# A change to a kernel

A Trainium2 kernel in raw Bass. Each change is traced through the code before it is run; then its result is given, and at the end why.

## The inputs

From the reference program:

~~~python
kernel_name = 'mk_decoder_preln_d2_seqx_r4_e046d4'
~~~

The reference program's inputs, by name, type and shape:

~~~text
x: float32 [4, 512, 512]
ctx_1024: float32 [4, 512, 256]
L0_attn_wq: float32 [2048, 512]
L0_attn_wk: float32 [512, 512]
L0_attn_wv: float32 [512, 512]
L0_attn_wo: float32 [512, 2048]
L0_xattn_Wq: float32 [128, 256]
L0_xattn_bq: float32 [128]
L0_xattn_Wk: float32 [128, 256]
L0_xattn_bk: float32 [128]
L0_ffn_lut: float32 [16]
L0_ffn_gate_idx: int32 [1376, 512]
L0_ffn_up_idx: int32 [1376, 512]
L0_ffn_down_idx: int32 [512, 1376]
L1_attn_W_attn: float32 [512, 1536]
L1_attn_W_proj: float32 [512, 512]
L1_attn_lambda_q1: float32 [512]
L1_attn_lambda_k1: float32 [512]
L1_attn_lambda_q2: float32 [512]
L1_attn_lambda_k2: float32 [512]
L1_xattn_in_proj_w: float32 [512, 256]
L1_xattn_conv_w: float32 [512, 4]
L1_xattn_conv_b: float32 [512]
L1_xattn_x_proj_w: float32 [48, 512]
L1_xattn_dt_proj_w: float32 [512, 16]
L1_xattn_dt_proj_b: float32 [512]
L1_xattn_A_log: float32 [512, 16]
L1_xattn_D: float32 [512]
L1_ffn_factors: float32 [8, 512, 512]
L1_ffn_bias: float32 [512]
~~~

## The kernel

This version passes the check below. Parts that the changes do not touch are left out, as marked.

~~~python
import math
from contextlib import ExitStack
import numpy as np
import concourse.bass as bass
from concourse import mybir
ALU = mybir.AluOpType
ACT = mybir.ActivationFunctionType
AX_X = mybir.AxisListType.X
F32 = mybir.dt.float32
F32R = mybir.dt.float32r
BF16 = mybir.dt.bfloat16
I32 = mybir.dt.int32
P = 128
B, T, D = 4, 512, 512
TT = T // P
KD = D // P
# ... lines 17 to 19 left out
HEADS, KV, HD = 16, 4, 128
# ... lines 21 to 24 left out
INTER = 1376
OT = -(-INTER // P)
LUT = 16
DH, DHD = 16, 16
LAMBDA_INIT = 0.8 - 0.6 * math.exp(-0.3 * 0)
DI, DS, DC, DR = 512, 16, 4, 16
ET = DI // P
NQ = 4
NS = 2
RANK = 8
W_UP, W_DOWN = KD * INTER, 2 * KD * INTER
W_ALL = W_DOWN + OT * D
CHUNKS = 64
CH = W_ALL // CHUNKS
class Ring:
    def __init__(self, full, free, steps, last_steps=None):
        self.full, self.free = full, free
        self.place, self.per = self.deal(steps)
        self.last_place = self.place if last_steps is None else self.deal(last_steps)[0]
    def deal(self, steps):
        per, place = [0] * len(self.full), {}
# ... lines 46 to 53 left out
    def at(self, step, i):
        b, nth = self.placed(step, i)
        return b, i * self.per[b] + nth + 1
    def wait_free(self, eng, i, out=None, consumed=()):
        need = {}
        if out is not None:
            b, nth = self.placed(out, i)
            need[b] = nth
        for step in consumed:
            b, nth = self.placed(step, i)
            need[b] = max(need.get(b, 0), nth + 1)
        for b, count in need.items():
            eng.wait_ge(self.free[b], i * self.per[b] + count + 1)
class Core:
    def __init__(self, nc):
        self.nc, self.taken = nc, []
    def sem(self, name):
        self.taken.append(self.nc.alloc_semaphore(name=name))
        return self.taken[-1]
    def sems(self, name, n):
        return [self.sem(f"{name}{k}") for k in range(n)]
# ... lines 75 to 80 left out
        self.ident = sb("ident", [P, P], F32)
        self.ident_bf = sb("ident_bf", [P, P], BF16)
        self.mask_bf = sb("mask_bf", [P, 2, 2 * P], BF16)
        self.minus_half = sb("minus_half", [P, TT], F32)
        self.ones = sb("ones", [P, P], F32)
class Norm:
    def __init__(self, core, sb, tag):
# ... lines 88 to 91 left out
        self.xn_ready = core.sem(f"{tag}_ln_xn")
# ... lines 93 to 96 left out
        self.xn = sb(f"{tag}_xn", [P, TT, D], F32)
def start_at_one(eng, *sems):
    for sem in sems:
        eng.sem_inc(sem, 1)
def wait_apart(eng, sem, value, waited):
    eng.wait_ge(sem, value)
    eng.sem_inc(waited, 1)
def passes(eng, one_pass):
# ... lines 105 to 111 stand in the diff
    wait_apart(dve, norm.stats_done, i * 2 + 1, norm.waited)
    for tt in range(TT):
        last = nc.vector.bn_aggr(norm.mean_var[:, tt, :], norm.stats[:, tt, :])
    last.then_inc(norm.stats_done, 1)
# ... lines 116 to 126 stand in the diff
        .then_inc(norm.rstd_ready, 1)
def norm_tensor(nc, pe, norm, ident, ring, banks, i, in_pass=None, tiles=range(KD)):
    pe.wait_ge(norm.xn_ready, (i + 1) * TT)
    for k in tiles:
        b, turn = ring.at(("xn", k), i if in_pass is None else in_pass)
        pe.wait_ge(ring.free[b], turn)
        for tt in range(TT):
            mm = nc.tensor.transpose(banks[b][:, tt * P:(tt + 1) * P],
                                     norm.xn[:, tt, k * P:(k + 1) * P], ident[:])
        mm.then_inc(ring.full[b], 1)
def stage_setup(core, sb, dram, x, consts):
# ... lines 138 to 140 left out
    with nc.Block() as block:
        @block.sync
        def _(sp):
            sp.dma_start(consts.ident[:], dram["identity"]).then_inc(loaded, 16)
# ... lines 145 to 148 left out
        def _(dve):
# ... lines 150 to 154 left out
class Lookup:
    PER_PASS = CHUNKS // B
    STEPS = 5
    def __init__(self, core, sb, dram, scratch):
        self.nc, self.dram, self.scratch = core.nc, dram, scratch
# ... lines 160 to 167 left out
        self.idx_in = core.sems("f_idx_in", 2)
        self.step_done = core.sem("f_step")
        self.stored = core.sem("f_stored")
    def load_table(self, sp):
        sp.dma_start(self.lut[:], self.dram["lut"].bitcast(I32).rearrange("(o l) -> o l", o=1)
                     .broadcast_to([P, LUT])).then_inc(self.lut_in, 16)
    def step_value(self, i, n, steps):
        return (i * self.PER_PASS + n) * self.STEPS + steps + 1
    def sync(self, sp, i):
        def store(n):
            sp.wait_ge(self.step_done, self.step_value(i, n, self.STEPS))
            sp.dma_start(self.scratch["weights"][:, bass.ds(i * (self.PER_PASS * CH) + n * CH, CH)],
                         self.picks[:, 0, :]).then_inc(self.stored, 16)
# ... lines 181 to 226 left out
def stage_window_attention(core, sb, psum, dram, x, consts, scratch):
    nc = core.nc
    scale = 1.0 / math.sqrt(HD)
# ... lines 230 to 235 left out
    norm = Norm(core, sb, "a")
    xn_t = sb("a_xn_t", [P, KD, T], F32)
# ... lines 238 to 248 left out
    banks = [psum(f"a_bank{b}", [P, 512], F32) for b in range(4)]
# ... lines 250 to 254 left out
        order = []
# ... lines 256 to 265 left out
    ring = Ring(core.sems("a_full", 4), core.sems("a_free", 4), steps(True), steps(False))
# ... lines 267 to 341 left out
            def weigh(i, g, tt):
                ring.wait_free(pe, i, ("pv", g, tt),
                               consumed=[("turn", g, tt, prev) for prev in range(min(tt, 1) + 1)])
                b, _ = ring.at(("pv", g, tt), i)
                for prev in range(min(tt, 1) + 1):
                    mm = nc.tensor.matmul(banks[b][:], v[:, tt - prev, g * HD:(g + 1) * HD],
                                          prob_t[:, tt % 2, prev, :],
                                          start=(prev == 0), stop=(prev == min(tt, 1)))
                mm.then_inc(ring.full[b], 1)
# ... lines 351 to 424 left out
            def features(ring, i):
                for k in (1, 3):
                    take(("xn", k), i, xn_t[:, k, :], ring)
# ... lines 428 to 486 left out
            def features(ring, i):
                for k in (0, 2):
                    take(("xn", k), i, xn_t[:, k, :], ring)
# ... lines 490 to 573 left out
def stage_context(core, sb, psum, dram, x, consts, scratch):
# ... lines 575 to 578 left out
    stored = core.sem("b_stored")
# ... lines 580 to 585 left out
    norm = Norm(core, sb, "b")
    xn_t = sb("b_xn_t", [P, KD, T], F32)
# ... lines 588 to 595 left out
    NB = 4
    banks = [psum(f"b_bank{b}", [P, 512], F32) for b in range(NB)]
    xn_steps = [("xn", k) for k in range(KD)]
    turn_steps = [("turn", n) for n in range(TT)]
    ring = Ring(core.sems("b_full", NB), core.sems("b_free", NB),
                [("q",), ("k",)] + [("energy", m) for m in range(TT)] + xn_steps + turn_steps
                + [("out", tt) for tt in range(TT)])
# ... lines 603 to 618 left out
    delta = sb("m_delta", [P, ET, T], F32)
    delta_u = sb("m_delta_u", [P, ET, T], F32)
# ... lines 621 to 641 left out
    with nc.Block() as block:
# ... lines 643 to 682 left out
            def weigh(i, tt):
                ring.wait_free(pe, i, ("out", tt), consumed=xn_steps + turn_steps if tt == 0 else ())
                b, _ = ring.at(("out", tt), i)
                for n in range(TT):
                    mm = nc.tensor.matmul(banks[b][:], xn_t[:, n, tt * P:(tt + 1) * P], att_t[:, n, :],
                                          start=(n == 0), stop=(n == TT - 1))
                mm.then_inc(ring.full[b], 1)
# ... lines 690 to 773 left out
        def _(dve):
            def add(i, tts):
                for tt in tts:
                    b, turn = ring.at(("out", tt), i)
                    dve.wait_ge(ring.full[b], turn)
                    nc.vector.tensor_tensor(x[:, i, tt, :], banks[b][:], x[:, i, tt, :], ALU.add) \
                        .then_inc(ring.free[b], 1)
# ... lines 781 to 783 left out
            def one_pass(i, more):
# ... lines 785 to 797 left out
                for tap in range(DC):
                    for et in range(ET):
                        src = padded[:, et, tap:tap + T]
                        if tap == 0:
                            b, turn = m_ring.at(("x", et), i)
                            dve.wait_ge(m_ring.free[b], turn + 1)
                            ins = nc.vector.tensor_scalar(conv[:, et, :], src, cols[:, et, 0:1], None, ALU.mult)
                        else:
                            dve.wait_ge(conv_step, i * (ET * DC) + (tap - 1) * ET + et + 2)
                            ins = nc.vector.scalar_tensor_tensor(
# ... lines 808 to 825 left out
                for et in range(ET):
                    b, turn = m_ring.at(("dt", et), i)
                    dve.wait_ge(m_ring.free[b], turn + 1)
                    nc.vector.scalar_tensor_tensor(out=e[:, et, :], in0=dt[:, et, :], scalar=-1.0, in1=dt[:, et, :],
                                                   op0=ALU.mult, op1=ALU.min).then_inc(neg_abs, 1)
# ... lines 831 to 848 left out
        def _(pool):
            def one_pass(i, more):
                for m in range(TT):
                    wait_apart(pool, rsum_ready, i * TT + m + 1, waited)
                    nc.gpsimd.tensor_scalar(att[:, m, :], att[:, m, :], rsum[:, m:m + 1], 1.0,
                                            ALU.mult, ALU.mult).then_inc(att_ready, 1)
# ... lines 855 to 859 left out
                wait_apart(pool, stored, i * STORES + 1, waited)
                for et in range(ET):
                    wait_apart(pool, u_ready, i * ET + et + 2, waited)
                    nc.gpsimd.tensor_scalar(d_u[:, et, :], u[:, et, :], cols[:, et, DC + 2:DC + 3], 1.0,
                                            ALU.mult, ALU.mult).then_inc(d_u_ready, 1)
                for et in range(ET):
                    wait_apart(pool, e_ready, i * ET + et + 1, waited)
                    nc.gpsimd.tensor_scalar(one_e[:, et, :], e[:, et, :], 1.0, 1.0, ALU.mult, ALU.add) \
                        .then_inc(one_e_ready, 1)
                if more:
                    norm_gpsimd(nc, pool, norm, consts.minus_half, i + 1)
                for et in range(ET):
                    pool.wait_ge(delta_ready, i * ET + et + 1)
                    nc.gpsimd.tensor_tensor(delta_u[:, et, :], delta[:, et, :], u[:, et, :], ALU.mult) \
                        .then_inc(products, 1)
            norm_gpsimd(nc, pool, norm, consts.minus_half, 0)
            nc.gpsimd.memset(factor_sum[:], 0.0).then_inc(factor_added, 1)
# ... lines 877 to 1044 stand in the diff
            return a[:, 0:W_DOWN].rearrange("p (k o) -> p k o", o=INTER)[:, :, o * P:o * P + width[o]]
        down = slice(W_DOWN + o * D, W_DOWN + (o + 1) * D)
        eng.dma_start(columns(weights).bitcast(I32), columns(scratch["weights"])).then_inc(weights_in[o], 16)
        eng.dma_start(weights[:, down].bitcast(I32), scratch["weights"][:, down]).then_inc(weights_in[o], 16)
# ... lines 1049 to 1171 stand in the diff
    HG = P // E2
    GROUPS = DH // HG
    VD = D // DH
    w = sb("d_w", [P, KD, 3 * D], F32)
    wp = sb("d_wp", [P, KD, D], F32)
    lam_v = sb("d_lam_v", [P, 4, D], F32)
    lam_s = sb("d_lam_s", [P, 6], F32)
    rowsel = sb("d_rowsel", [P, 2], F32)
    coef = sb("d_coef", [P, 1], F32)
    norm = Norm(core, sb, "d")
    xn_t = sb("d_xn_t", [P, KD, T], F32)
    hi = sb("d_hi", [P, 2, T], F32R)
    lo = sb("d_lo", [P, 2, T], F32R)
# ... lines 1185 to 1192 left out
    banks = [psum(f"d_bank{b}", [P, 512], F32) for b in range(4)]
# ... lines 1194 to 1196 left out
    ROWS = HG * TT
# ... lines 1198 to 1201 left out
    def steps(more):
        order = []
# ... lines 1204 to 1213 left out
    ring = Ring(core.sems("d_full", 4), core.sems("d_free", 4), steps(True), steps(False))
    first = Ring(core.sems("d_first_full", 4), core.sems("d_first_free", 4),
                 xn_steps + [("q", 0), ("k", 0), ("q", 1), ("k", 1)] + v_steps
                 + rows_steps(0, 0, ROWS) + [("neg", 0)])
    w_in = core.sems("d_in_w", 4)
# ... lines 1219 to 1222 left out
    stacked = core.sems("d_stacked", 2)
    max_in = core.sem("d_max_in")
    prob_used = core.sem("d_prob_used")
    score_full = core.sems("d_score_full", 2)
# ... lines 1227 to 1231 left out
    FILLS = HG // 2 * TT
    with nc.Block() as block:
        @block.sync
        def _(sp):
# ... lines 1236 to 1239 left out
            for n in range(3):
                part = slice(n * D, (n + 1) * D)
# ... lines 1242 to 1253 left out
            def one_pass(i, more):
                for g in range(GROUPS):
                    if more or g + 2 < GROUPS:
                        stack(ring, i, (g + 2) % GROUPS)
# ... lines 1258 to 1261 left out
        def _(pe):
            start_at_one(pe, *exp_done, acc_free, *stacked, prob_used, acc_full, *ring.free, *first.free)
            def project(ring, in_pass, kind, g):
                b, turn = ring.at((kind, g), in_pass)
                pe.wait_ge(ring.free[b], turn)
                lo = "qk".index(kind) * D + g * P
                for k in range(KD):
                    mm = nc.tensor.matmul(banks[b][:], w[:, k, lo:lo + P], xn_t[:, k, :],
                                          start=(k == 0), stop=(k == KD - 1))
                mm.then_inc(ring.full[b], 1)
            def values(ring, in_pass, tt):
                b, turn = ring.at(("v", tt), in_pass)
                pe.wait_ge(ring.free[b], turn)
                for k in range(KD):
                    mm = nc.tensor.matmul(banks[b][:], xn_t[:, k, tt * P:(tt + 1) * P],
# ... lines 1277 to 1378 left out
            def features(ring, in_pass):
                for k in (1, 3):
                    b, turn = ring.at(("xn", k), in_pass)
                    act.wait_ge(ring.full[b], turn)
                    nc.scalar.copy(xn_t[:, k, :], banks[b][:]).then_inc(ring.free[b], 1)
# ... lines 1384 to 1441 left out
            def features(ring, in_pass):
                for k in (0, 2):
                    b, turn = ring.at(("xn", k), in_pass)
                    dve.wait_ge(ring.full[b], turn)
                    nc.vector.tensor_copy(xn_t[:, k, :], banks[b][:]).then_inc(ring.free[b], 1)
# ... lines 1447 to 1541 left out
            def one_pass(i, more):
                for g in range(GROUPS):
                    if more or g + 1 < GROUPS:
                        store_maxima(ring, i, (g + 1) % GROUPS)
                    if g == 0 and more:
                        norm_gpsimd(nc, pool, norm, consts.minus_half, i + 1)
# ... lines 1548 to 1550 left out
def stage_gate_and_mix(core, sb, psum, dram, x, consts, scratch):
# ... lines 1552 to 1556 left out
    y_in = core.sems("g_y_in", B)
    silu_done = core.sem("g_silu")
    gated = core.sem("g_gated")
    norm = Norm(core, sb, "r")
    factors = sb("r_factors", [P, KD, D], F32)
    bias = sb("r_bias", [P, D], F32)
    xn_t = sb("r_xn_t", [P, KD, T], F32)
# ... lines 1564 to 1566 left out
    stored = core.sem("r_stored")
    banks = [psum(f"r_bank{b}", [P, 512], F32) for b in range(8)]
# ... lines 1569 to 1571 left out
    ring = Ring(core.sems("r_full", 8), core.sems("r_free", 8), gate_steps + out_steps + xn_steps, out_steps)
    first = Ring(core.sems("r_first_full", 8), core.sems("r_first_free", 8), gate_steps + xn_steps)
    def passes(eng, one_pass):
        with eng.Fori(0, B - 2) as i:
            one_pass(i, True, True)
        one_pass(B - 2, True, False)
        one_pass(B - 1, False, False)
    with nc.Block() as block:
        @block.sync
        def _(sp):
            def one_pass(i, *_):
                for tt in range(TT):
                    b, turn = ring.at(("out", tt), i)
                    sp.wait_ge(ring.free[b], turn + 1)
                    sp.dma_start(dram["out"][i, tt * P:(tt + 1) * P, :], x[:, i, tt, :]).then_inc(stored, 16)
# ... lines 1587 to 1631 left out
            def features(ring, in_pass):
                for k in range(KD):
                    b, turn = ring.at(("xn", k), in_pass)
                    act.wait_ge(ring.full[b], turn)
                    nc.scalar.copy(xn_t[:, k, :], banks[b][:]).then_inc(ring.free[b], 1)
            def one_pass(i, more, more2):
                if more2:
                    silu(i + 2)
                if more:
                    features(ring, i)
# ... lines 1642 to 1646 left out
        def _(pool):
            def gate(ring, in_pass, i, before=True):
                if before:
                    for tt in range(TT):
                        b, turn = ring.at(("gate", tt), in_pass)
                        pool.wait_ge(ring.full[b], turn)
                for et in range(ET):
                    pool.wait_ge(silu_done, i * ET + et + 2)
                    nc.gpsimd.tensor_tensor(gy[:, et, :], y[:, i, et, :], z[:, et, :], ALU.mult).then_inc(gated, 1)
# ... lines 1656 to 1659 left out
            def one_pass(i, more, more2):
                if more:
                    norm_gpsimd(nc, pool, norm, consts.minus_half, i + 1)
                if more2:
                    norm_gpsimd(nc, pool, gate_norm, consts.minus_half, i + 2)
                    gate(ring, i, i + 2)
                if more:
                    add_bias(i + 1)
# ... lines 1668 to 1679 left out
        def _(dve):
# ... lines 1681 to 1693 left out
            def one_pass(i, more, more2):
# ... lines 1695 to 1700 left out
                for tt in range(TT):
# ... lines 1702 to 1704 left out
                    nc.vector.scalar_tensor_tensor(out=x[:, i, tt, :], in0=banks[b][:],
                                                   scalar=1.0 / math.sqrt(RANK), in1=x[:, i, tt, :],
                                                   op0=ALU.mult, op1=ALU.add).then_inc(ring.free[b], 1)
# ... lines 1708 to 1713 left out
def program(nc, dram):
    scratch = {
        "bc": nc.dram_tensor("scan_bc", [B, 2 * DS, T], F32, kind="Internal").ap(),
        "delta": nc.dram_tensor("scan_delta", [B, P, ET, T], F32, kind="Internal").ap(),
        "delta_u": nc.dram_tensor("scan_delta_u", [B, P, ET, T], F32, kind="Internal").ap(),
        "factor_sum": nc.dram_tensor("mix_factors", [P, KD, D], F32, kind="Internal").ap(),
        "weights": nc.dram_tensor("ffn_weights", [P, W_ALL], I32, kind="Internal").ap(),
        "y": nc.dram_tensor("scan_y", [B, P, ET, T], F32, kind="Internal").ap(),
    }
    with ExitStack() as whole:
        core = Core(nc)
# ... lines 1725 to 1727 left out
        sb, _ = keeper(whole)
        x = sb("x_res", [P, B, TT, D], F32)
        consts = Consts(sb)
        with ExitStack() as stage:
            sb, psum = keeper(stage)
# ... lines 1733 to 1738 left out
def laid_out(v):
    c = np.ascontiguousarray
    out = {
# ... lines 1742 to 1745 left out
        "x_bq": v["L0_xattn_bq"], "x_bk": v["L0_xattn_bk"],
        "lut": v["L0_ffn_lut"],
        "lq1": v["L1_attn_lambda_q1"], "lk1": v["L1_attn_lambda_k1"],
        "lq2": v["L1_attn_lambda_q2"], "lk2": v["L1_attn_lambda_k2"], "d_wp": v["L1_attn_W_proj"],
        "m_in_t": c(v["L1_xattn_in_proj_w"].T), "m_x_t": c(v["L1_xattn_x_proj_w"].T),
        "m_dt_t": c(v["L1_xattn_dt_proj_w"].T), "m_a_log": v["L1_xattn_A_log"],
# ... lines 1752 to 1757 stand in the diff
    down[:INTER] = v["L0_ffn_down_idx"].T
    out["idx"] = c(np.concatenate([tiles(v["L0_ffn_gate_idx"].T), tiles(v["L0_ffn_up_idx"].T), tiles(down)],
                                  axis=1))
    w = v["L1_attn_W_attn"].reshape(D, 3 * D)
    part = lambda n: w[:, n * (D // 2):(n + 1) * (D // 2)].reshape(D, DH, DHD)
    out["d_w"] = c(np.concatenate([np.concatenate([part(0), part(2)], axis=2).reshape(D, D),
                                   np.concatenate([part(1), part(3)], axis=2).reshape(D, D),
                                   w[:, 2 * D:]], axis=1))
    half = HD // 2
    inv_freq = (1.0 / np.float32(10000.0) ** (np.arange(half, dtype=np.float32) / np.float32(half)))
    freqs = np.outer(np.arange(T, dtype=np.float32), inv_freq.astype(np.float32))
    cos, sin = np.cos(freqs).T.astype(np.float32), np.sin(freqs).T.astype(np.float32)
    out["cos2"], out["sin2"] = c(np.concatenate([cos, cos])), c(np.concatenate([-sin, sin]))
    out["identity"] = np.eye(P, dtype=np.float32)
    row, col = np.arange(P)[:, None], np.arange(2 * P)[None, :]
    own = (col - P <= row) & (col >= P)
# ... lines 1774 to 1783 left out
    dram = {n[3:]: nc.dram_tensor(n, a.shape, mybir.dt.from_np(a.dtype), kind="ExternalInput").ap()
            for n, a in arrays.items()}
# ... lines 1786 to 1788 left out
~~~

## The check

Each version is built for the chip and then run in the instruction-level simulator with its race detector on. The run must end, and the outputs must be finite and agree with the reference within bounds. A version can fail by a data race, a semaphore race, a deadlock, NaN or inf, wrong values, a read of memory that it has not written, or a refusal by the build. The simulator fills memory that was never written with NaN and refuses most reads of bytes that still belong to an earlier tile.

## Change 1, to the kernel above

~~~diff
--- before.py
+++ after.py
@@ -105,7 +105,7 @@
     with eng.Fori(0, B - 1) as i:
         one_pass(i, True)
     one_pass(B - 1, False)
-def norm_vector(nc, dve, norm, x, i):
+def norm_stats(nc, dve, norm, x, i):
     for tt in range(TT):
         last = nc.vector.bn_stats(norm.stats[:, tt, :], x[:, i, tt, :])
     last.then_inc(norm.stats_done, 1)
@@ -116,11 +116,15 @@
     dve.wait_ge(norm.stats_done, i * 2 + 2)
     nc.vector.tensor_scalar(norm.var_eps[:], norm.mean_var[:, :, 1], EPS, None, ALU.add) \
         .then_inc(norm.var_ready, 1)
+def norm_apply(nc, dve, norm, x, i):
     dve.wait_ge(norm.rstd_ready, i + 1)
     for tt in range(TT):
         nc.vector.tensor_scalar(norm.xn[:, tt, :], x[:, i, tt, :], norm.mean_var[:, tt, 0:1],
                                 norm.rstd[:, tt:tt + 1], ALU.subtract, ALU.mult) \
             .then_inc(norm.xn_ready, 1)
+def norm_vector(nc, dve, norm, x, i):
+    norm_stats(nc, dve, norm, x, i)
+    norm_apply(nc, dve, norm, x, i)
 def norm_gpsimd(nc, pool, norm, minus_half, i):
     pool.wait_ge(norm.var_ready, i + 1)
     nc.gpsimd.tensor_tensor(norm.rstd[:], norm.var_eps[:], minus_half[:], ALU.pow) \
@@ -877,168 +881,238 @@
             pool.wait_ge(w_rest_in, 16 * 4)
             passes(pool, one_pass)
 class Scan:
-    QUADS = DS // NQ
-    PER_QUAD = ET * NQ // NS
-    CHUNKS = QUADS * PER_QUAD
-    POSITIONS = CHUNKS + 6
-    SLOTS = 4
+    N = 16 * 2 * B
+    PAIRS = N // 2
+    SLOTS = 5
+    ROWS = 3
     def __init__(self, core, sb, psum, dram, scratch, consts):
         self.nc, self.dram, self.scratch, self.consts = core.nc, dram, scratch, consts
         self.a = sb("s_a", [P, ET, DS], F32)
-        self.delta = sb("s_delta", [P, ET, T], F32)
-        self.delta_u = sb("s_delta_u", [P, ET, T], F32)
-        self.y = sb("s_y", [P, ET, T], F32)
-        self.bc = sb("s_bc", [P, 2, 2, NQ, T], F32)
-        self.decay = sb("s_decay", [P, 2, NS, T], F32)
-        self.state = sb("s_state", [P, self.SLOTS, NS, T], F32)
-        self.pair = sb("s_pair", [P, self.SLOTS, T], F32)
-        self.banks = [psum(f"s_bank{b}", [P, 512], F32) for b in range(2)]
+        self.delta = sb("s_delta", [P, 2, 2, T], F32)
+        self.delta_u = sb("s_delta_u", [P, 2, 2, T], F32)
+        self.y = sb("s_y", [P, 2, T], F32)
+        self.b_rows = sb("s_b_rows", [P, self.ROWS, 2, T], F32)
+        self.c_parts = sb("s_c_parts", [2 * DS, 2, T], F32R)
+        self.c_raw = sb("s_c_raw", [2 * DS, T], F32)
+        self.c_hi = sb("s_c_hi", [2 * DS, T], F32R)
+        self.pick_raw = sb("s_pick_raw", [2 * DS, DS + 1], F32)
+        self.c_pick = sb("s_c_pick", [2 * DS, DS], F32R)
+        self.state = sb("s_state", [P, self.SLOTS, 2, T], F32)
+        self.pair = sb("s_pair", [P, 2, 2, T], F32)
+        self.decay = [psum(f"s_decay{k}", [P, T], F32) for k in range(2)]
+        self.c_bank = [psum(f"s_c{k}", [P, T], F32) for k in range(2)]
+        self.y_bank = [psum(f"s_y{k}", [P, T], F32) for k in range(2)]
         self.a_in = core.sem("s_a_in")
         self.a_step = core.sem("s_a_step")
-        self.seq_in = core.sem("s_seq_in")
+        self.pick_in = core.sem("s_pick_in")
+        self.delta_in = core.sems("s_delta_in", 2)
+        self.delta_u_in = core.sems("s_delta_u_in", 2)
         self.y_in = core.sem("s_y_in")
-        self.bc_in = core.sems("s_bc_in", 2)
-        self.decay_ready = core.sems("s_decay", self.SLOTS)
-        self.input_ready = core.sems("s_input", self.SLOTS)
-        self.scanned = core.sems("s_scanned", self.SLOTS)
-        self.weighed = core.sems("s_weighed", self.SLOTS)
-        self.paired = core.sems("s_paired", self.SLOTS)
-        self.summed = core.sems("s_summed", self.SLOTS)
-        self.added = core.sems("s_added", 2)
+        self.b_in = core.sems("s_b_in", self.ROWS)
+        self.c_in = core.sem("s_c_in")
+        self.picked = core.sem("s_picked")
+        self.c_rounded = core.sem("s_c_rounded")
+        self.c_split = core.sem("s_c_split")
         self.stored = core.sem("s_stored")
-    def wait(self, eng, sems, i, c):
-        eng.wait_ge(sems[c % self.SLOTS], i * (self.CHUNKS // self.SLOTS) + c // self.SLOTS + 2)
-    def wait_added(self, eng, i, c):
-        n = c // 2
-        eng.wait_ge(self.added[n % 2], i * (self.CHUNKS // 4) + n // 2 + 2)
-    def wait_bc(self, eng, i, q):
-        eng.wait_ge(self.bc_in[q % 2], i * (self.QUADS // 2 * 32) + (q // 2 + 1) * 32)
-    def place(self, c):
-        return c // self.PER_QUAD, c % self.PER_QUAD * NS // NQ, c * NS % NQ
-    def load_a(self, sp):
+        self.decayed = core.sem("s_decayed")
+        self.fed = core.sem("s_fed")
+        self.scanned = core.sem("s_scanned")
+        self.c_spread = core.sem("s_c_spread")
+        self.weighed = core.sem("s_weighed")
+        self.paired = core.sem("s_paired")
+        self.summed = core.sem("s_summed")
+        self.y_taken = core.sem("s_y_taken")
+    def sync_setup(self, sp):
         sp.dma_start(self.a[:], self.dram["m_a_log"].rearrange("(k p) n -> p k n", p=P)).then_inc(self.a_in, 16)
-    def sync(self, sp, i):
-        scratch = self.scratch
-        for c in range(-self.SLOTS, 0):
-            self.wait(sp, self.weighed, i, c)
-        sp.dma_start(self.delta[:], scratch["delta"][i]).then_inc(self.seq_in, 16)
-        sp.dma_start(self.delta_u[:], scratch["delta_u"][i]).then_inc(self.seq_in, 16)
-        for q in range(self.QUADS):
-            if q == 2:
-                sp.wait_ge(self.stored, i * 16 + 1)
-                sp.dma_start(self.y[:], scratch["y"][i]).then_inc(self.y_in, 16)
-            for c in range(self.SLOTS if q else 0):
-                self.wait(sp, self.weighed, i, (q - 1) * self.PER_QUAD - 1 - c)
-            for n in range(2):
-                rows = scratch["bc"][i, n * DS + q * NQ:n * DS + (q + 1) * NQ, :]
-                sp.dma_start(self.bc[:, q % 2, n], rows.rearrange("(o n) t -> o n t", o=1)
-                             .broadcast_to([P, NQ, T])).then_inc(self.bc_in[q % 2], 16)
-        for c in (-1, -3):
-            self.wait_added(sp, i + 1, c)
-        sp.dma_start(scratch["y"][i], self.y[:]).then_inc(self.stored, 16)
+        sp.dma_start(self.pick_raw[:], self.dram["c_pick"]).then_inc(self.pick_in, 16)
+    def load_half(self, sp, h):
+        i, own, s = h // 2, slice(h % 2 * 2, h % 2 * 2 + 2), h % 2
+        if h >= 2:
+            sp.wait_ge(self.decayed, 32 * (h - 1))
+        sp.dma_start(self.delta[:, s], self.scratch["delta"][i, :, own, :]).then_inc(self.delta_in[s], 16)
+        if h >= 2:
+            sp.wait_ge(self.fed, 16 * (h - 1))
+        sp.dma_start(self.delta_u[:, s], self.scratch["delta_u"][i, :, own, :]).then_inc(self.delta_u_in[s], 16)
+        if h % 2 == 0:
+            if i:
+                sp.wait_ge(self.c_split, i)
+            for part in range(2):
+                sp.dma_start(self.c_raw[part * DS:(part + 1) * DS, :], self.scratch["bc"][i, DS:2 * DS, :]) \
+                    .then_inc(self.c_in, 16)
+        if h:
+            sp.wait_ge(self.stored, h * 16)
+        sp.dma_start(self.y[:], self.scratch["y"][i, :, own, :]).then_inc(self.y_in, 16)
+    def load_rows(self, sp, r):
+        i, n, s = r // 16, r % 8 * 2, r % self.ROWS
+        if r >= self.ROWS:
+            sp.wait_ge(self.fed, 2 * (r - self.ROWS) + 2)
+        sp.dma_start(self.b_rows[:, s], self.scratch["bc"][i, n:n + 2, :].rearrange("(o n) t -> o n t", o=1)
+                     .broadcast_to([P, 2, T])).then_inc(self.b_in[s], 16)
+    def store_half(self, sp, h):
+        sp.wait_ge(self.y_taken, 2 * h + 2)
+        sp.dma_start(self.scratch["y"][h // 2, :, h % 2 * 2:h % 2 * 2 + 2, :], self.y[:]) \
+            .then_inc(self.stored, 16)
+    def sync(self, sp):
+        self.load_half(sp, 0)
+        for h in range(2 * B):
+            for r in range(8 * h, 8 * h + 8):
+                self.load_rows(sp, r)
+                if r == 8 * h + 4:
+                    if h:
+                        self.store_half(sp, h - 1)
+                    if h + 1 < 2 * B:
+                        self.load_half(sp, h + 1)
+        self.store_half(sp, 2 * B - 1)
     def sync_end(self, sp):
-        sp.wait_ge(self.stored, B * 16 + 1)
+        sp.wait_ge(self.stored, 2 * B * 16)
+    def spread_c(self, pe, c):
+        i = c // 32
+        if c == 0:
+            pe.wait_ge(self.picked, 1)
+        if c % 32 == 0:
+            pe.wait_ge(self.c_split, i + 1)
+        if c >= 2:
+            pe.wait_ge(self.weighed, c - 1)
+        n = c % 16
+        self.nc.tensor.matmul(self.c_bank[c % 2][:], self.c_pick[:, n:n + 1].broadcast_to([2 * DS, P]),
+                              self.c_parts[:, i % 2, :], start=True, stop=True).then_inc(self.c_spread, 1)
+    def sum_pair(self, pe, k):
+        h = k // 8
+        if k % 8 == 0 and h:
+            pe.wait_ge(self.y_taken, 2 * h)
+        pe.wait_ge(self.paired, k + 1)
+        for e in range(2):
+            mm = self.nc.tensor.matmul(self.y_bank[e][:], self.consts.ident[:], self.pair[:, k % 2, e, :],
+                                       start=(k % 8 == 0), stop=(k % 8 == 7))
+        mm.then_inc(self.summed, 1)
     def tensor_setup(self, pe):
-        start_at_one(pe, self.stored, *self.scanned, *self.weighed, *self.paired, *self.summed, *self.added)
-    def tensor(self, i, p):
-        pe, nc, c = self.nc.tensor, self.nc, p - 4
-        if not 0 <= c < self.CHUNKS:
-            return
-        self.wait(pe, self.paired, i, c)
-        if c % 2 == 0:
-            self.wait_added(pe, i, c - 4)
-        nc.tensor.matmul(self.banks[c // 2 % 2][:], self.consts.ident[:], self.pair[:, c % self.SLOTS, :],
-                         start=(c % 2 == 0), stop=(c % 2 == 1)).then_inc(self.summed[c % self.SLOTS], 1)
+        self.spread_c(pe, 0)
+    def tensor(self, pe, c):
+        if c + 1 < self.N:
+            self.spread_c(pe, c + 1)
+        if c % 2 == 0 and c >= 4:
+            self.sum_pair(pe, (c - 4) // 2)
+    def tensor_end(self, pe):
+        for k in range(self.PAIRS - 2, self.PAIRS):
+            self.sum_pair(pe, k)
     def scalar_setup(self, act):
         act.wait_ge(self.a_in, 16)
         self.nc.scalar.activation(self.a[:], self.a[:], ACT.Exp).then_inc(self.a_step, 1)
-        act.wait_ge(self.a_step, 3)
-    def scalar(self, i, p):
-        act, c = self.nc.scalar, p
-        if c >= self.CHUNKS:
-            return
-        if c == 0:
-            act.wait_ge(self.seq_in, i * 32 + 32)
-        self.wait(act, self.scanned, i, c - 2)
-        q, et, n = self.place(c)
-        for u in range(NS):
-            st = q * NQ + n + u
-            ins = self.nc.scalar.activation(self.decay[:, c % 2, u, 1:], self.delta[:, et, 1:], ACT.Exp,
-                                            scale=self.a[:, et, st:st + 1])
-        ins.then_inc(self.decay_ready[c % self.SLOTS], 1)
-    def gpsimd(self, i, p):
-        pool, s = self.nc.gpsimd, p % self.SLOTS
-        if p < self.CHUNKS:
-            q, et, n = self.place(p)
-            if p == 0:
-                pool.wait_ge(self.seq_in, i * 32 + 32)
-            if p % self.PER_QUAD == 0:
-                self.wait_bc(pool, i, q)
-            self.wait(pool, self.paired, i, p - self.SLOTS)
-            pool.tensor_tensor(self.state[:, s], self.bc[:, q % 2, 0, n:n + NS],
-                               self.delta_u[:, et, :].rearrange("p (o t) -> p o t", o=1)
-                               .broadcast_to([P, NS, T]), ALU.mult).then_inc(self.input_ready[s], 1)
-        c = p - 2
-        if 0 <= c < self.CHUNKS:
-            s = c % self.SLOTS
-            self.wait(pool, self.weighed, i, c)
-            self.wait(pool, self.summed, i, c - self.SLOTS)
-            pool.tensor_tensor(self.pair[:, s, :], self.state[:, s, 0, :], self.state[:, s, 1, :], ALU.add) \
-                .then_inc(self.paired[s], 1)
+        act.wait_ge(self.pick_in, 16)
+        self.nc.scalar.copy(self.c_pick[:], self.pick_raw[:, 0:DS]).then_inc(self.picked, 1)
+        self.round_c(act, 0)
+        act.wait_ge(self.a_step, 2)
+    def round_c(self, act, i):
+        act.wait_ge(self.c_in, (i + 1) * 32)
+        if i:
+            act.wait_ge(self.c_split, i)
+        self.nc.scalar.copy(self.c_hi[:], self.c_raw[:]).then_inc(self.c_rounded, 1)
+    def scalar(self, act, c):
+        h, n = c // 16, c % 16
+        if n == 0:
+            act.wait_ge(self.delta_in[h % 2], (h // 2 + 1) * 16)
+        for e in range(2):
+            u = 2 * c + e
+            if u >= 2:
+                act.wait_ge(self.scanned, u - 1)
+            self.nc.scalar.activation(self.decay[u % 2][:], self.delta[:, h % 2, e, :], ACT.Exp,
+                                      scale=self.a[:, h % 2 * 2 + e, n:n + 1]).then_inc(self.decayed, 1)
+        if c % 32 == 23 and c // 32 + 1 < B:
+            self.round_c(act, c // 32 + 1)
+    def feed(self, pool, c):
+        h, s = c // 16, c % self.SLOTS
+        if c % 16 == 0:
+            pool.wait_ge(self.delta_u_in[h % 2], (h // 2 + 1) * 16)
+        if c % 2 == 0:
+            r = c // 2
+            pool.wait_ge(self.b_in[r % self.ROWS], (r // self.ROWS + 1) * 16)
+        if c >= self.SLOTS:
+            pool.wait_ge(self.paired, (c - self.SLOTS) // 2 + 1)
+        row = self.b_rows[:, c // 2 % self.ROWS, c % 2, :].rearrange("p (o t) -> p o t", o=1)
+        pool.tensor_tensor(self.state[:, s], row.broadcast_to([P, 2, T]), self.delta_u[:, h % 2], ALU.mult) \
+            .then_inc(self.fed, 1)
+    def add_pair(self, pool, k):
+        pool.wait_ge(self.weighed, 2 * k + 2)
+        if k >= 2:
+            pool.wait_ge(self.summed, k - 1)
+        pool.tensor_tensor(self.pair[:, k % 2], self.state[:, 2 * k % self.SLOTS], self.state[:, (2 * k + 1) % self.SLOTS],
+                           ALU.add).then_inc(self.paired, 1)
+    def gpsimd_setup(self, pool):
+        for c in range(2):
+            self.feed(pool, c)
+    def gpsimd(self, pool, c):
+        if c + 2 < self.N:
+            self.feed(pool, c + 2)
+        if c % 2 == 1 and c >= 3:
+            self.add_pair(pool, (c - 3) // 2)
+    def gpsimd_end(self, pool):
+        self.add_pair(pool, self.PAIRS - 1)
     def vector_setup(self, dve):
-        self.nc.vector.memset(self.decay[:, :, :, 0:1], 0.0).then_inc(self.a_step, 1)
-        dve.wait_ge(self.a_step, 2)
+        dve.wait_ge(self.a_step, 1)
         self.nc.vector.tensor_scalar(self.a[:], self.a[:], -1.0, None, ALU.mult).then_inc(self.a_step, 1)
-    def vector(self, i, p):
-        dve = self.nc.vector
-        if p < self.CHUNKS:
-            s = p % self.SLOTS
-            dve.wait_ge(self.decay_ready[s], i * (self.CHUNKS // self.SLOTS) + p // self.SLOTS + 1)
-            dve.wait_ge(self.input_ready[s], i * (self.CHUNKS // self.SLOTS) + p // self.SLOTS + 1)
-            flat = self.state[:, s].rearrange("p n t -> p (n t)")
-            dve.tensor_tensor_scan(flat, self.decay[:, p % 2].rearrange("p n t -> p (n t)"), flat,
-                                   0.0, ALU.mult, ALU.add).then_inc(self.scanned[s], 1)
-        c = p - 1
-        if 0 <= c < self.CHUNKS:
-            s = c % self.SLOTS
-            q, et, n = self.place(c)
-            self.wait(dve, self.scanned, i, c)
-            if c % self.PER_QUAD == 0:
-                self.wait_bc(dve, i, q)
-            dve.tensor_tensor(self.state[:, s], self.state[:, s], self.bc[:, q % 2, 1, n:n + NS], ALU.mult) \
-                .then_inc(self.weighed[s], 1)
-        c = p - 6
-        if c >= 0 and c % 2 == 1:
-            q, et, _ = self.place(c)
-            if c == 1:
-                dve.wait_ge(self.y_in, i * 16 + 16)
-            self.wait(dve, self.summed, i, c)
-            if q > 0:
-                self.wait_added(dve, i, c - self.PER_QUAD)
-            dve.tensor_tensor(self.y[:, et, :], self.banks[c // 2 % 2][:], self.y[:, et, :], ALU.add) \
-                .then_inc(self.added[c // 2 % 2], 1)
+        self.split_c(dve, 0)
+    def split_c(self, dve, i):
+        if i == 0:
+            dve.wait_ge(self.pick_in, 16)
+        dve.wait_ge(self.c_rounded, i + 1)
+        if i >= 2:
+            dve.wait_ge(self.c_spread, 32 * (i - 1))
+        dve.scalar_tensor_tensor(out=self.c_parts[:, i % 2, :], in0=self.c_hi[:].bitcast(F32),
+                                 scalar=self.pick_raw[:, DS:DS + 1], in1=self.c_raw[:],
+                                 op0=ALU.mult, op1=ALU.add).then_inc(self.c_split, 1)
+    def scan(self, dve, c, e):
+        u, s = 2 * c + e, c % self.SLOTS
+        dve.wait_ge(self.decayed, u + 1)
+        if e == 0:
+            dve.wait_ge(self.fed, c + 1)
+        dve.tensor_tensor_scan(self.state[:, s, e, :], self.decay[u % 2][:], self.state[:, s, e, :],
+                               0.0, ALU.mult, ALU.add).then_inc(self.scanned, 1)
+    def weigh(self, dve, c):
+        s = c % self.SLOTS
+        dve.wait_ge(self.scanned, 2 * c + 2)
+        dve.wait_ge(self.c_spread, c + 1)
+        row = self.c_bank[c % 2][:].rearrange("p (o t) -> p o t", o=1)
+        dve.tensor_tensor(self.state[:, s], self.state[:, s], row.broadcast_to([P, 2, T]), ALU.mult) \
+            .then_inc(self.weighed, 1)
+    def take_y(self, dve, h):
+        dve.wait_ge(self.y_in, (h + 1) * 16)
+        dve.wait_ge(self.summed, 8 * h + 8)
+        for e in range(2):
+            dve.tensor_tensor(self.y[:, e, :], self.y_bank[e][:], self.y[:, e, :], ALU.add) \
+                .then_inc(self.y_taken, 1)
+    def vector(self, dve, c):
+        self.scan(dve, c, 0)
+        if c:
+            self.weigh(dve, c - 1)
+        self.scan(dve, c, 1)
+        if c % 32 == 24 and c // 32 + 1 < B:
+            self.split_c(dve, c // 32 + 1)
+        if c % 16 == 3 and c > 16:
+            self.take_y(dve, c // 16 - 1)
+    def vector_end(self, dve):
+        self.weigh(dve, self.N - 1)
+        self.take_y(dve, 2 * B - 1)
 def stage_ffn(core, sb, psum, dram, x, consts, scratch):
     nc = core.nc
     weights = sb("c_weights", [P, W_ALL], F32)
     weights_in = core.sems("c_weights_in", OT)
     norm = Norm(core, sb, "c")
     xn_t = sb("c_xn_t", [P, KD, T], F32)
-    h_t = sb("c_h_t", [P, 2, T], F32)
+    h_t = sb("c_h_t", [P, OT, T], F32)
     scan = Scan(core, sb, psum, dram, scratch, consts)
-    NB = 2
-    banks = [psum(f"c_bank{b}", [P, 512], F32) for b in range(NB)]
-    out = [psum(f"c_out{tt}", [P, 512], F32) for tt in range(TT)]
-    order = [("xn", k) for k in range(KD)]
-    for o in range(OT):
-        order += [("gate", o), ("up", o)]
-    ring = Ring(core.sems("c_full", NB), core.sems("c_free", NB), order)
-    h_used = core.sem("c_h_used")
-    out_full = core.sem("c_out_full")
-    out_free = core.sem("c_out_free")
+    banks = [psum(f"c_bank{b}", [P, 512], F32) for b in range(2)]
+    full = core.sems("c_full", 2)
+    free = core.sems("c_free", 2)
     width = [min(P, INTER - o * P) for o in range(OT)]
-    NORM_AT = 9
-    share = lambda o: min(max(o - 1, 0), OT - 2) * scan.POSITIONS // (OT - 2)
-    positions = [list(range(share(o), share(o + 1))) for o in range(OT)]
+    FILLS = 2 * OT
+    SPLIT = ((0, 4), (4, 8), (8, OT))
+    PIECES = FILLS + TT * len(SPLIT) + 1
+    USES = KD // 2 + OT + TT // 2
+    STATS_AT, NORM_AT = FILLS + 2, FILLS + 6
+    chunks = [range(j * 32 // PIECES, (j + 1) * 32 // PIECES) for j in range(PIECES)]
+    xn_turn = lambda i, k: i * USES + k // 2
+    fill_turn = lambda i, o: i * USES + KD // 2 + o
+    down_turn = lambda i, tt: i * USES + KD // 2 + OT + tt // 2
     EARLY = 2
     def load_weights(eng, o):
         def columns(a):
@@ -1049,123 +1123,122 @@
     with nc.Block() as block:
         @block.sync
         def _(sp):
+            scan.sync_setup(sp)
             for o in range(EARLY):
                 load_weights(sp, o)
-            scan.load_a(sp)
-            with sp.Fori(0, B) as i:
-                scan.sync(sp, i)
+            scan.sync(sp)
             scan.sync_end(sp)
         @block.tensor
         def _(pe):
-            start_at_one(pe, out_free, h_used, *ring.free)
-            scan.tensor_setup(pe)
-            def down(i, o):
-                b, turn = ring.at(("up", o), i)
-                pe.wait_ge(ring.free[b], turn + 1)
-                if o == 0:
-                    pe.wait_ge(out_free, i * TT + 1)
-                for tt in range(TT):
-                    mm = nc.tensor.matmul(out[tt][:], h_t[0:width[o], o % 2, tt * P:(tt + 1) * P],
+            def wait_free(b, turn):
+                if turn:
+                    pe.wait_ge(free[b], turn)
+            def features(i):
+                pe.wait_ge(norm.xn_ready, (i + 1) * TT)
+                for k in range(KD):
+                    wait_free(k % 2, xn_turn(i, k))
+                    for tt in range(TT):
+                        mm = nc.tensor.transpose(banks[k % 2][:, tt * P:(tt + 1) * P],
+                                                 norm.xn[:, tt, k * P:(k + 1) * P], consts.ident[:])
+                    mm.then_inc(full[k % 2], 1)
+            def fill(i, j):
+                o, b = j // 2, j % 2
+                if j == 0:
+                    for k in (KD - 2, KD - 1):
+                        pe.wait_ge(free[k % 2], xn_turn(i, k) + 1)
+                if i == 0 and b == 0:
+                    pe.wait_ge(weights_in[o], 32)
+                wait_free(b, fill_turn(i, o))
+                for k in range(KD):
+                    lo = b * W_UP + k * INTER + o * P
+                    mm = nc.tensor.matmul(banks[b][0:width[o], :], weights[:, lo:lo + width[o]], xn_t[:, k, :],
+                                          start=(k == 0), stop=(k == KD - 1))
+                mm.then_inc(full[b], 1)
+            def down(i, tt, part):
+                b = tt % 2
+                if part == 0:
+                    wait_free(b, down_turn(i, tt))
+                pe.wait_ge(free[1], fill_turn(i, SPLIT[part][1] - 1) + 1)
+                for o in range(*SPLIT[part]):
+                    mm = nc.tensor.matmul(banks[b][:], h_t[0:width[o], o, tt * P:(tt + 1) * P],
                                           weights[0:width[o], W_DOWN + o * D:W_DOWN + (o + 1) * D],
                                           start=(o == 0), stop=(o == OT - 1))
-                mm.then_inc(h_used if o < OT - 1 else out_full, 1)
-            def one_pass(i, more):
-                ring.wait_free(pe, i, consumed=[("xn", k) for k in range(KD)])
-                for o in range(OT):
-                    at = positions[o]
-                    pe.wait_ge(weights_in[o], 16 * 2)
-                    for n, (kind, base) in enumerate((("gate", 0), ("up", W_UP))):
-                        b, turn = ring.at((kind, o), i)
-                        pe.wait_ge(ring.free[b], turn)
-                        for k in range(KD):
-                            lo = base + k * INTER + o * P
-                            mm = nc.tensor.matmul(banks[b][0:width[o], :], weights[:, lo:lo + width[o]],
-                                                  xn_t[:, k, :], start=(k == 0), stop=(k == KD - 1))
-                        mm.then_inc(ring.full[b], 1)
-                        if at:
-                            scan.tensor(i, at[n])
-                    if o == OT - 1 and more:
-                        norm_tensor(nc, pe, norm, consts.ident, ring, banks, i + 1, tiles=(0, 1))
-                    if o:
-                        down(i, o - 1)
-                    if o == OT - 1 and more:
-                        norm_tensor(nc, pe, norm, consts.ident, ring, banks, i + 1, tiles=(2, 3))
-                    for p in at[2:]:
-                        scan.tensor(i, p)
-                down(i, OT - 1)
-            norm_tensor(nc, pe, norm, consts.ident, ring, banks, 0)
-            passes(pe, one_pass)
+                if part == len(SPLIT) - 1:
+                    mm.then_inc(full[b], 1)
+            features(0)
+            for i in range(B):
+                for j in range(PIECES):
+                    if j < FILLS:
+                        fill(i, j)
+                    elif j < PIECES - 1:
+                        down(i, *divmod(j - FILLS, len(SPLIT)))
+                    elif i + 1 < B:
+                        features(i + 1)
+                    if i == 0 and j == 0:
+                        scan.tensor_setup(pe)
+                    for c in chunks[j]:
+                        scan.tensor(pe, 32 * i + c)
+            scan.tensor_end(pe)
         @block.scalar
         def _(act):
-            def evacuate(i):
-                for k in (1, 3):
-                    b, turn = ring.at(("xn", k), i)
-                    act.wait_ge(ring.full[b], turn)
-                    nc.scalar.copy(xn_t[:, k, :], banks[b][:]).then_inc(ring.free[b], 1)
-            def one_pass(i, more):
-                for o in range(OT):
-                    if o == 1:
-                        act.wait_ge(h_used, i * (OT - 1) + 1)
-                    elif o == 0:
-                        act.wait_ge(out_free, i * TT + 1)
-                    else:
-                        act.wait_ge(h_used, i * (OT - 1) + o)
-                    for p in positions[o][:2]:
-                        scan.scalar(i, p)
-                    b, turn = ring.at(("gate", o), i)
-                    act.wait_ge(ring.full[b], turn)
-                    nc.scalar.activation(h_t[0:width[o], o % 2, :], banks[b][0:width[o], :], ACT.Silu) \
-                        .then_inc(ring.free[b], 1)
-                    for p in positions[o][2:]:
-                        scan.scalar(i, p)
-                if more:
-                    evacuate(i + 1)
-            evacuate(0)
+            def features(i):
+                for k in range(KD):
+                    act.wait_ge(full[k % 2], xn_turn(i, k) + 1)
+                    nc.scalar.copy(xn_t[:, k, :], banks[k % 2][:]).then_inc(free[k % 2], 1)
+            def gate(i, o):
+                act.wait_ge(full[0], fill_turn(i, o) + 1)
+                nc.scalar.activation(h_t[0:width[o], o, :], banks[0][0:width[o], :], ACT.Silu) \
+                    .then_inc(free[0], 1)
+            scan.scalar_setup(act)
+            features(0)
             for o in range(EARLY, OT):
                 load_weights(act, o)
-            scan.scalar_setup(act)
-            passes(act, one_pass)
+            for i in range(B):
+                for j in range(PIECES):
+                    for c in chunks[j]:
+                        scan.scalar(act, 32 * i + c)
+                    if j < FILLS and j % 2 == 1:
+                        gate(i, j // 2)
+                    if j == PIECES - 1 and i + 1 < B:
+                        features(i + 1)
         @block.vector
         def _(dve):
-            def evacuate(i):
-                for k in (0, 2):
-                    b, turn = ring.at(("xn", k), i)
-                    dve.wait_ge(ring.full[b], turn)
-                    nc.vector.tensor_copy(xn_t[:, k, :], banks[b][:]).then_inc(ring.free[b], 1)
-            def one_pass(i, more):
-                for o in range(OT):
-                    for p in positions[o][:2]:
-                        scan.vector(i, p)
-                    b, turn = ring.at(("gate", o), i)
-                    dve.wait_ge(ring.free[b], turn + 1)
-                    b, turn = ring.at(("up", o), i)
-                    dve.wait_ge(ring.full[b], turn)
-                    nc.vector.tensor_tensor(h_t[0:width[o], o % 2, :], banks[b][0:width[o], :],
-                                            h_t[0:width[o], o % 2, :], ALU.mult).then_inc(ring.free[b], 1)
-                    for p in positions[o][2:]:
-                        scan.vector(i, p)
-                    if o == NORM_AT and more:
-                        norm_vector(nc, dve, norm, x, i + 1)
-                if more:
-                    evacuate(i + 1)
-                dve.wait_ge(out_full, i + 1)
-                for tt in range(TT):
-                    nc.vector.tensor_tensor(x[:, i, tt, :], out[tt][:], x[:, i, tt, :], ALU.add) \
-                        .then_inc(out_free, 1)
-            norm_vector(nc, dve, norm, x, 0)
-            evacuate(0)
+            def lift(i, o):
+                dve.wait_ge(free[0], fill_turn(i, o) + 1)
+                dve.wait_ge(full[1], fill_turn(i, o) + 1)
+                nc.vector.tensor_tensor(h_t[0:width[o], o, :], banks[1][0:width[o], :],
+                                        h_t[0:width[o], o, :], ALU.mult).then_inc(free[1], 1)
+            def add(i, tt):
+                dve.wait_ge(full[tt % 2], down_turn(i, tt) + 1)
+                nc.vector.tensor_tensor(x[:, i, tt, :], banks[tt % 2][:], x[:, i, tt, :], ALU.add) \
+                    .then_inc(free[tt % 2], 1)
+            norm_stats(nc, dve, norm, x, 0)
+            norm_apply(nc, dve, norm, x, 0)
             scan.vector_setup(dve)
-            passes(dve, one_pass)
+            for i in range(B):
+                for j in range(PIECES):
+                    if 2 <= j <= FILLS and j % 2 == 0:
+                        lift(i, j // 2 - 1)
+                    if j > FILLS and (j - FILLS) % len(SPLIT) == 0:
+                        add(i, (j - FILLS) // len(SPLIT) - 1)
+                    if i + 1 < B and j == STATS_AT:
+                        norm_stats(nc, dve, norm, x, i + 1)
+                    if i + 1 < B and j == NORM_AT:
+                        norm_apply(nc, dve, norm, x, i + 1)
+                    for c in chunks[j]:
+                        scan.vector(dve, 32 * i + c)
+            scan.vector_end(dve)
         @block.gpsimd
         def _(pool):
-            def one_pass(i, more):
-                for o in range(OT):
-                    for p in positions[o]:
-                        scan.gpsimd(i, p)
-                    if o == NORM_AT and more:
+            norm_gpsimd(nc, pool, norm, consts.minus_half, 0)
+            scan.gpsimd_setup(pool)
+            for i in range(B):
+                for j in range(PIECES):
+                    if i + 1 < B and j == STATS_AT + 1:
                         norm_gpsimd(nc, pool, norm, consts.minus_half, i + 1)
-            norm_gpsimd(nc, pool, norm, consts.minus_half, 0)
-            passes(pool, one_pass)
+                    for c in chunks[j]:
+                        scan.gpsimd(pool, 32 * i + c)
+            scan.gpsimd_end(pool)
 def stage_diff_attention(core, sb, psum, dram, x, consts, scratch):
     nc = core.nc
     E2 = 2 * DHD
@@ -1752,6 +1825,8 @@
         "m_cols": c(np.concatenate([v["L1_xattn_conv_w"], v["L1_xattn_conv_b"][:, None],
                                     v["L1_xattn_dt_proj_b"][:, None], v["L1_xattn_D"][:, None]], axis=1)),
         "factors": v["L1_ffn_factors"], "bias": v["L1_ffn_bias"],
+        "c_pick": c(np.concatenate([np.tile(np.eye(DS), (2, 1)), -np.repeat([[0.0], [1.0]], DS, axis=0)], axis=1)
+                    .astype(np.float32)),
     }
     tiles = lambda a: a.reshape(-1, P, a.shape[1]).transpose(1, 0, 2).reshape(P, -1)
     down = np.zeros((OT * P, D), v["L0_ffn_down_idx"].dtype)
~~~

### Trace

1. The hunks in order.
 - `norm_vector` is split into `norm_stats` and `norm_apply`, with the same instructions and semaphores.
 - `Scan` is rewritten. `delta` and `delta_u` as two slots of a half each, a half-size `y`, a 3-row `b_rows` ring, `c_raw`/`c_hi`/`c_parts`/`c_pick`, 5 `state` slots and 2 `pair` slots are new. So are six PSUM tensors, and single counting semaphores that start at 0.
 - `stage_ffn` changes `h_t` to [P, 11, T], keeps two banks with hand-counted `full`/`free`, and unrolls all four passes over 35 pieces.
 - `laid_out` gains `c_pick`, [32, 17] float32.

2. Space. The old Scan took 256+3·8192+32768+8192+16384+8192 = 90368 bytes per partition. The new one takes 256+8192+8192+4096+12288+4096+2048+2048+68+64+20480+8192 = 70020. `h_t` grows from 4096 to 22528. The net change is a decrease of 1916 bytes. PSUM holds 2 decay, 2 c, 2 y and 2 ffn tensors, each 2 KiB, which is exactly eight banks. Space closes.

3. Operands. Are the new ones legal? `tensor_tensor_scan` reads decay from PSUM and state from SBUF, and `weigh` has one PSUM input, so the one-PSUM-input rule of the Trainium skill's PSUM page holds. `activation` writes fp32 to PSUM. Pool touches only `state`, `b_rows`, `delta_u` and `pair`, all in SBUF. The spread matmul has K=32, M=128, N=512, with both operands F32R. Nothing here is refused on the printed rules.

4. C values. Rows 0-15 of `pick_raw[:, 16]` hold -0 and rows 16-31 hold -1. `c_parts` is therefore round(raw) above and raw-hi below, and column n of the doubled identity adds hi[n]+lo[n]. The arithmetic is right. `c_hi` is written by `round_c` and read after `c_rounded` reaches i+1.

5. FFN banks. USES = 2+11+2 = 15 per bank. For pass 0, bank 0 serves xn at turns 0,1, fills at 2..12 and downs at 13,14; pass 1 begins at 15. `add` runs at j = 25, 28, 31, 34 for tt 0..3. `lift` runs at j = 2..22 for o 0..10. `free[0]` is raised by both ScalarE and VectorE, but TensorE waits for each turn before the next fill, so the increments form a chain. This closes.

6. Chunk placement. `j*32//35` leaves j = 0, 11, 23 empty, and c=0 runs at j=1, c=1 at j=2, c=2 at j=3, c=3 at j=4. Four passes give 128 chunks, equal to N.

7. Setup order. ScalarE does exp (`a_step`=1), then `c_pick` and `round_c(0)`, then waits for `a_step` 2. VectorE finishes `norm_apply(0)`, negates `a` (`a_step`=2) and runs `split_c(0)`. SP has issued `pick_raw`, and `c_raw` inside `load_half(sp, 0)`, which has no blocking wait for h=0. TensorE needs `weights_in[0]` for its first fill, loaded by SP beforehand. Setup proceeds.

8. Pool by hand. `gpsimd_setup` feeds chunks 0 and 1, so `fed` becomes 2. `gpsimd(0)`, `gpsimd(1)` and `gpsimd(2)` feed 2, 3 and 4, filling slots 2, 3, 4, and `fed` becomes 5. Rows r=0,1,2 have been loaded without any wait on `fed`.
 `gpsimd(3)` first runs `if c + 2 < self.N: self.feed(pool, c + 2)`, that is `feed(5)`. There `c >= self.SLOTS` holds and the code executes `pool.wait_ge(self.paired, (c - self.SLOTS) // 2 + 1)`, which is `paired >= 1`.
 Who raises `paired`? Only `add_pair`, on Pool itself. It is called by `if c % 2 == 1 and c >= 3`, so its first call is in `gpsimd(3)`, after `feed(5)`. Does any start value help? The old `start_at_one(pe, ..., *self.paired, ...)` is removed, and the new `tensor_setup` only calls `spread_c(pe, 0)`. `paired` therefore stays 0 and Pool blocks on its own later instruction for ever.

9. Is this only a bad count, with slot 0 already free? Chunk 5 reuses slot 0, whose chunk 0 belongs to pair 0, not yet added. The wait guards a real reuse, so it is in the wrong place in the order rather than spurious. Pool's queue is strict FIFO in the Trainium skill's TensorE page, so `add_pair(0)` cannot pass the blocked instruction.

10. SP by hand. For h=0, `load_rows` for r=3 waits `fed >= 2` and r=4 waits `fed >= 4`; both are met by `fed`=5. Then `r == 8 * h + 4` and h=0 skip the store and call `load_half(sp, 1)`. With h=1 it loads `delta` and `delta_u` into half 1 and reaches `sp.wait_ge(self.stored, h * 16)`, which is `stored >= 16`.
 The first increment of `stored` comes from `store_half(sp, 0)`, issued on SP at h=1, r=12, after this wait. `stored` is also no longer started at one. SP blocks too, independently of step 8. `load_rows(5)` never runs, so even with Pool free the feed of chunk 10 would wait for `b_in[2]` at 32 for ever.

11. Remaining engines. VectorE scans chunks up to 4 and then waits at `scan(5, 0)` for `fed >= 6`. ScalarE then stalls on `scanned`, and TensorE on `weighed` or, in `tensor(4)`, on `paired >= 1` from `sum_pair(pe, 0)`. All engines stop in pass 0.

12. Could a race come first? For chunks 0-4, `decay[u % 2]` is rewritten after `scanned >= u - 1`, `c_bank` after `weighed >= c - 1`, and each `state` slot is fresh. `scan` waits for both `decayed` and `fed`; `weigh` waits for `scanned >= 2c+2` and `c_spread >= c+1`. No unordered access appears in that prefix.

13. Weighing. Two circular waits hold on every schedule: Pool at `feed(5)` against its own `add_pair(0)`, and SP at `load_half(1)` against its own `store_half(0)`. Neither depends on timing, and nothing printed fails before them. The forecast is a hang in the first pass of the FFN stage.

Verdict before the run: it deadlocks (chance of passing: 2 in 100).

### Result

The version deadlocked.

~~~text
DeadlockException: Deadlock detected!
simulate(): machine quiescent with 28 timeline(s) still parked — deadlock:
  core 0 I-5698: parked on SemWait { wait: SyncWait { sync_type: semaphore, id: 131, ant_name: Some("s_stored"), wait_mode: sem_ge_imm, wait_value: Some(16), wait_reg: None }, receive_overhead_ns: 0 }
  core 0 I-5948: parked on SemWait { wait: SyncWait { sync_type: semaphore, id: 137, ant_name: Some("s_paired"), wait_mode: sem_ge_imm, wait_value: Some(1), wait_reg: None }, receive_overhead_ns: 29 }
  core 0 I-7185: parked on SemWait { wait: SyncWait { sync_type: semaphore, id: 134, ant_name: Some("s_scanned"), wait_mode: sem_ge_imm, wait_value: Some(11), wait_reg: None }, receive_overhead_ns: 8 }
[cut]
~~~

## Trying a fix

Steps 8 and 10 found both faults: `s_paired` at 1 is Pool's wait in `feed(5)`, `s_stored` at 16 is SP's in `load_half(sp, 1)`, and `s_scanned` at 11 is ScalarE starved at chunk 6. Each producer must precede its wait; the message is cut.

~~~diff
--- before.py
+++ after.py
@@ -940,4 +940,6 @@
                 sp.dma_start(self.c_raw[part * DS:(part + 1) * DS, :], self.scratch["bc"][i, DS:2 * DS, :]) \
                     .then_inc(self.c_in, 16)
+    def load_y(self, sp, h):
+        i, own = h // 2, slice(h % 2 * 2, h % 2 * 2 + 2)
         if h:
             sp.wait_ge(self.stored, h * 16)
@@ -963,4 +965,5 @@
                     if h + 1 < 2 * B:
                         self.load_half(sp, h + 1)
+                    self.load_y(sp, h)
         self.store_half(sp, 2 * B - 1)
     def sync_end(self, sp):
@@ -1042,8 +1045,8 @@
             self.feed(pool, c)
     def gpsimd(self, pool, c):
+        if c % 2 == 1 and c >= 3:
+            self.add_pair(pool, (c - 3) // 2)
         if c + 2 < self.N:
             self.feed(pool, c + 2)
-        if c % 2 == 1 and c >= 3:
-            self.add_pair(pool, (c - 3) // 2)
     def gpsimd_end(self, pool):
         self.add_pair(pool, self.PAIRS - 1)
~~~

`add_pair(0)` needs `weighed` 2, reached with only three chunks fed, so `feed(5)` then finds `paired` at 1; later odd positions repeat this. `load_y(h)` follows `store_half(h - 1)` and precedes `take_y(h)` by eleven chunks. Space and counts are unchanged. The risk is a fault that the hang hid: the later halves, `take_y`, the later passes' rounded C rows and the later FFN bank turns have not run. Counted by hand, they close. Chance of passing: 83 in 100.

The patched version passed the check.

The run confirms the build, the order and the values in the simulator; the patched version was not run on a chip. It cures both waits, though neither hunk was tested alone. `feed` now queues behind `add_pair`, and y loads later. A sixth `state` slot would also break Pool's cycle, for 4096 bytes per partition; whether they fit was not tried. "`s_paired` at 1 is Pool's wait": `sum_pair(pe, 0)` waits for the same count, and I-5948 lies between SP's I-5698 and ScalarE's I-7185, as the tensor block does in the code. The printed line is therefore more likely TensorE's, with Pool's own wait in the part that is cut. "by eleven chunks": `take_y(7)`, in `vector_end`, is eight after chunk 120.

## Why change 1 failed

Where the instruction that first meets a reuse wait is issued on the waiting engine itself, it must be issued before that wait. For Pool the rule comes from the issue order and the strict FIFO queue; for SP, from the issue order.

Before the change, Pool's reuse wait reached four positions back and its add only two. SP loaded y at `q == 2` and stored it at the pass's end, so its wait looked back to the previous pass.

A chip should hang too, since no instruction ahead of either wait raises its semaphore (inferred, not run).

The trace in hindsight. The forecast of a hang was right, and steps 8 and 10 decided it.

Step 11 left TensorE open between two waits. In `tensor(4)`, `spread_c` needs `weighed >= 4`, which `weigh(3)` supplies, so `paired >= 1` is where it stops. The patched version has neither cycle, and its pass supports the space, PSUM and operand checks of steps 2 and 3 in the simulator. No deciding line was left out.

To carry over. When a change adds prefetch, or replaces semaphores started at one with ones that start at 0, find for each reuse wait the instruction that first meets it. If that instruction is issued later on the same engine's in-order stream, or waits in turn, through other engines, for one that is, the kernel hangs.
